# Rescheduling of the per-image mean matmul and of the vector engine's chunk sums, and a new word type for the window-row copies

A Trainium2 kernel in raw Bass, reviewed for correctness before it was run.

## The reference

~~~python
import numpy as np
import jax
import jax.numpy as jnp
def _softmax(x, axis=-1):
    return jax.nn.softmax(x, axis=axis)
def _gelu(x):
    return jax.nn.gelu(x, approximate=True)
def _silu(x):
    return jax.nn.silu(x)
def _sigmoid(x):
    return jax.nn.sigmoid(x)
def _layernorm(x, axis=-1, eps=1e-5):
    m = jnp.mean(x, axis=axis, keepdims=True)
    v = jnp.var(x, axis=axis, keepdims=True)
    return (x - m) / jnp.sqrt(v + eps)
def _scatter_add(tgt, idx, src, axis=0):
    return tgt.at[idx].add(src)
def _segment_sum(src, seg, n):
    return jax.ops.segment_sum(src, seg, n)
kernel_name = 'mk_conv_preact_d1_conv_nchw32_f22e5e'
def setup_inputs(seed: int = 0):
    np.random.seed(seed)
    _w = jnp.asarray
    def _rec_inputs():
        import jax
        import jax.numpy as jnp
        _gk = jax.random.key(seed)
        x = -9.26e-05 + 0.9999 * jax.random.normal(jax.random.fold_in(_gk, 1), (8, 32, 384, 384), jnp.float32)
        return x
    x = _rec_inputs()
    def _L0_conv_setup():
        import jax, jax.numpy as jnp
        import numpy as np
        from jax import lax
        def ste_sign(t):
            return t + lax.stop_gradient(jnp.sign(t) - t)
        key = jax.random.key(seed)
        kx, kw = jax.random.split(key)
        x = jax.random.normal(kx, (8, 32, 384, 384), dtype=jnp.float32)
        W = jax.random.normal(kw, (32, 32, 3, 3), dtype=jnp.float32)
        return {'x': x, 'W': W}
    _L0_conv_all = _L0_conv_setup()
    _L0_conv_in = {k: v for k, v in _L0_conv_all.items() if k in ('W', )}
    del _L0_conv_all
    return {
        "x": x,
        "L0_conv_W": _L0_conv_in["W"],
    }
def reference(x, L0_conv_W):
    import jax
    import jax.numpy as jnp
    def _L0_conv_ref(x, W):
        import jax, jax.numpy as jnp
        import numpy as np
        from jax import lax
        def ste_sign(t):
            return t + lax.stop_gradient(jnp.sign(t) - t)
        xb = ste_sign(x)
        wb = ste_sign(W)
        out = lax.conv_general_dilated(xb, wb, window_strides=(1, 1), padding=[(1, 1), (1, 1)], dimension_numbers=('NCHW', 'OIHW', 'NCHW'))
        return out
    def _gn(v, G=16, eps=1e-5):
        B_, C_, H_, W_ = v.shape
        g = v.reshape(B_, G, C_ // G, H_, W_)
        m = jnp.mean(g, axis=(2, 3, 4), keepdims=True)
        s = jnp.var(g, axis=(2, 3, 4), keepdims=True)
        return ((g - m) / jnp.sqrt(s + eps)).reshape(v.shape)
    def _ln_c(v, eps=1e-6):
        m = jnp.mean(v, axis=1, keepdims=True)
        s = jnp.var(v, axis=1, keepdims=True)
        return (v - m) / jnp.sqrt(s + eps)
    def _ln_t(v, eps=1e-5):
        m = jnp.mean(v, axis=-1, keepdims=True)
        s = jnp.var(v, axis=-1, keepdims=True)
        return (v - m) / jnp.sqrt(s + eps)
    def _to_tokens(v):
        B_, C_, H_, W_ = v.shape
        return v.reshape(B_, C_, H_ * W_).transpose(0, 2, 1)
    def _from_tokens(t, like):
        B_, C_, H_, W_ = like.shape
        return t.transpose(0, 2, 1).reshape(B_, C_, H_, W_)
    x = x + _L0_conv_ref(_gn(x), L0_conv_W)
    return x
_drawn_inputs = setup_inputs
def setup_inputs(seed=0):
    import zlib
    import numpy as np
    out = dict(_drawn_inputs(seed))
    spreads = {}
    factors = {}
    for name, (base, spread) in spreads.items():
        noise = np.random.default_rng([zlib.crc32(name.encode()), seed]).standard_normal(out[name].shape)
        drawn = base * np.exp(spread * noise) if base else spread * noise
        out[name] = jnp.asarray(drawn.astype(out[name].dtype))
    for name, factor in factors.items():
        out[name] = (out[name] * factor).astype(out[name].dtype)
    return out
~~~

## The kernel before

This version passed the check below.

~~~python
from contextlib import ExitStack
import numpy as np
import concourse.bass as bass
from concourse import mybir
BATCH, CH, H, W = 8, 32, 384, 384
GROUP_CH = 2
TAPS = 3
ROWS = 128 // CH
BLOCKS = 4
CHUNKS = H // (ROWS * BLOCKS)
FREE = BLOCKS * W
TOTAL = BATCH * CHUNKS
UNROLL = 4
GROUPS = CHUNKS // UNROLL
RING = 32
RING_GROUPS = RING // UNROLL
LOAD_LAG = 2
WINDOWS = UNROLL
LEAD = 3
SETS = 2
BANK = 512
PITCH = W + 4
TILE = 64
MEAN_AT = 2
WINDOW_ROWS = ((0, 1, 2, -1), (4, 1, 2, 3))
OUT_ROWS = ((0, 1), (2, 3))
def build(nc, x, weights, same_group, out):
    F32, BF16, I32 = mybir.dt.float32, mybir.dt.bfloat16, mybir.dt.int32
    ACT, ALU, AX = mybir.ActivationFunctionType, mybir.AluOpType, mybir.AxisListType
    with ExitStack() as stack:
        sbuf = lambda name, shape, dt: stack.enter_context(nc.sbuf_tensor(name, shape, dt))
        sem = lambda name: stack.enter_context(nc.semaphore(name))
        ring = sbuf("ring", [128, RING, FREE], F32)
        win_a = sbuf("win_a", [128, WINDOWS * BLOCKS, PITCH], BF16)
        win_b = sbuf("win_b", [128, WINDOWS * BLOCKS, PITCH], BF16)
        raw_weights = sbuf("raw_weights", [128, 2 * TAPS * TILE], F32)
        sign_weights = sbuf("sign_weights", [128, 2 * TAPS * TILE], BF16)
        group_matrix = sbuf("group_matrix", [128, 128], F32)
        chunk_sums = sbuf("chunk_sums", [128, CHUNKS], F32)
        image_sum = sbuf("image_sum", [128, 1], F32)
        minus_mean = sbuf("minus_mean", [128, 1], F32)
        psum = [stack.enter_context(nc.psum_tensor(f"psum_{s}", [128, BLOCKS, BANK], F32)) for s in range(SETS)]
        loaded = [sem(f"loaded_{d}") for d in range(UNROLL)]
        stored = [sem(f"stored_{d}") for d in range(UNROLL)]
        constants_in = sem("constants_in")
        windows_zeroed = sem("windows_zeroed")
        summed = sem("summed")
        image_summed = sem("image_summed")
        group_summed = sem("group_summed")
        mean_taken = sem("mean_taken")
        signed = sem("signed")
        rows_copied = sem("rows_copied")
        row_above_ready = sem("row_above_ready")
        row_below_ready = sem("row_below_ready")
        convolved = sem("convolved")
        added = sem("added")
        words_a, words_b = win_a[:].bitcast(F32), win_b[:].bitcast(F32)
        r0, r3, most = slice(0, CH), slice(3 * CH, 4 * CH), slice(0, 3 * CH)
        SLOTS = WINDOWS * BLOCKS
        block = stack.enter_context(nc.Block())
        @block.sync
        def _(sp):
            def load(group, d, slot_group):
                sp.dma_start(ring[:, slot_group * UNROLL + d, :], x[group * UNROLL + d]).then_inc(loaded[d], 16)
            sp.dma_start(raw_weights[:], weights).then_inc(constants_in, 16)
            sp.dma_start(group_matrix[:], same_group).then_inc(constants_in, 16)
            def standing_alone(*waits):
                counts = [(semaphore, sp.to_reg(count)) for semaphore, count in waits]
                sp.wait_ge(constants_in, 32)
                for semaphore, count in counts:
                    sp.wait_ge(semaphore, count)
            def store(group, d):
                sp.dma_start(out[group * UNROLL + d],
                             ring[:, (group % RING_GROUPS) * UNROLL + d, :]).then_inc(stored[d], 16)
            def reload(group, d):
                standing_alone((stored[d], group * 16 + 16), (loaded[d], (group + RING_GROUPS) * 16))
                load(group + RING_GROUPS, d, group % RING_GROUPS)
            for d in range(UNROLL):
                load(0, d, 0)
            with sp.Fori(1, RING_GROUPS) as group:
                for d in range(UNROLL):
                    standing_alone((loaded[d], group * 16))
                    load(group, d, group)
            refills = BATCH * GROUPS - RING_GROUPS
            for d in range(UNROLL):
                sp.wait_ge(added, d + SETS + 1)
                store(0, d)
                if d >= LOAD_LAG:
                    sp.wait_ge(stored[d - LOAD_LAG], 16)
                    sp.wait_ge(loaded[d - LOAD_LAG], RING_GROUPS * 16)
                    load(RING_GROUPS, d - LOAD_LAG, 0)
            with sp.Fori(1, refills) as group:
                for d in range(UNROLL):
                    standing_alone((added, group * UNROLL + (d + SETS + 1)))
                    store(group, d)
                    if d >= LOAD_LAG:
                        reload(group, d - LOAD_LAG)
                    else:
                        reload(group - 1, d - LOAD_LAG + UNROLL)
            for d in range(UNROLL - LOAD_LAG, UNROLL):
                sp.wait_ge(stored[d], refills * 16)
                sp.wait_ge(loaded[d], (BATCH * GROUPS - 1) * 16)
                load(BATCH * GROUPS - 1, d, (refills - 1) % RING_GROUPS)
            with sp.Fori(refills, BATCH * GROUPS) as group:
                for d in range(UNROLL):
                    standing_alone((added, group * UNROLL + (d + SETS + 1)), (stored[d], group * 16))
                    store(group, d)
            for d in range(UNROLL):
                sp.wait_ge(stored[d], BATCH * GROUPS * 16)
        @block.vector
        def _(dve):
            def chunk_sum(group, column_group, d):
                dve.wait_ge(loaded[d], group * 16 + 16)
                nc.vector.tensor_reduce(chunk_sums[:, bass.ds(column_group * UNROLL + d, 1)],
                                        ring[:, (group % RING_GROUPS) * UNROLL + d, :],
                                        AX.X, ALU.add).then_inc(summed, 1)
            def image_total(image):
                dve.wait_ge(summed, (image + 1) * CHUNKS)
                nc.vector.tensor_reduce(image_sum[:], chunk_sums[:], AX.X, ALU.add).then_inc(image_summed, 1)
            def add(group, d):
                n = group * UNROLL + d
                slot = ring[:, (group % RING_GROUPS) * UNROLL + d, :].rearrange("p (k w) -> p k w", k=BLOCKS)
                dve.wait_ge(convolved, n + WINDOWS + 1)
                nc.vector.tensor_tensor(slot, psum[d % SETS][:, :, 0:W], slot, ALU.add).then_inc(added, 1)
            def rows_below(group, d, above=True):
                n = group * UNROLL + d
                k, end = d * BLOCKS, (d + 1) * BLOCKS
                dve.wait_ge(rows_copied, n + 1)
                if d > 0:
                    nc.vector.tensor_copy(win_b[r0, k - 1:end - 1], win_a[r0, k:end]).then_inc(row_below_ready, 1)
                else:
                    if above:
                        nc.vector.tensor_copy(win_b[r0, SLOTS - 1:SLOTS], win_a[r0, 0:1]).then_inc(row_below_ready, 1)
                    nc.vector.tensor_copy(win_b[r0, k:end - 1], win_a[r0, k + 1:end])
            def below_image():
                nc.vector.memset(win_b[r0, SLOTS - 1:SLOTS], 0).then_inc(row_below_ready, 1)
            def image(b, sum_next, sum_after):
                for d in range(LEAD):
                    rows_below(b * GROUPS, d, above=False)
                with dve.Fori(0, GROUPS - 1) as g:
                    for d in range(UNROLL):
                        if d + LEAD < UNROLL:
                            rows_below(b * GROUPS + g, d + LEAD)
                        else:
                            rows_below(b * GROUPS + g + 1, d + LEAD - UNROLL)
                        add(b * GROUPS + g, d)
                        if sum_next:
                            chunk_sum((b + 1) * GROUPS + g + 1, g + 1, d)
                if sum_next:
                    image_total(b + 1)
                    dve.wait_ge(image_summed, b + 2)
                for d in range(UNROLL):
                    if d + LEAD < UNROLL:
                        rows_below(b * GROUPS + (GROUPS - 1), d + LEAD)
                    elif d + LEAD == UNROLL:
                        below_image()
                    add(b * GROUPS + (GROUPS - 1), d)
                    if sum_after:
                        chunk_sum((b + 2) * GROUPS, 0, d)
            dve.sem_inc(added, SETS)
            with dve.Fori(0, GROUPS) as g:
                for d in range(UNROLL):
                    chunk_sum(g, g, d)
            image_total(0)
            dve.wait_ge(image_summed, 1)
            for d in range(UNROLL):
                chunk_sum(GROUPS, 0, d)
            with dve.Fori(0, BATCH - 2) as b:
                image(b, True, True)
            image(BATCH - 2, True, False)
            image(BATCH - 1, False, False)
        @block.scalar
        def _(act):
            act.wait_ge(constants_in, 32)
            nc.scalar.activation(sign_weights[:], raw_weights[:], ACT.Sign).then_inc(signed, 1)
            act.wait_ge(windows_zeroed, 1)
            with act.Fori(0, BATCH) as b:
                act.wait_ge(signed, b * CHUNKS + 1)
                act.wait_ge(group_summed, b + 1)
                nc.scalar.activation(minus_mean[:], psum[0][:, 0, 0:1], ACT.Copy,
                                     scale=-1.0 / (GROUP_CH * H * W)).then_inc(mean_taken, 1)
                act.wait_ge(mean_taken, b + 1)
                with act.Fori(0, GROUPS) as g:
                    for d in range(UNROLL):
                        n = (b * GROUPS + g) * UNROLL + d
                        act.wait_ge(convolved, n + 1)
                        slot = ring[:, ((b * GROUPS + g) % RING_GROUPS) * UNROLL + d, :]
                        nc.scalar.activation(win_b[:, d * BLOCKS:(d + 1) * BLOCKS, 1:1 + W],
                                             slot.rearrange("p (k w) -> p k w", k=BLOCKS),
                                             ACT.Sign, bias=minus_mean[:]).then_inc(signed, 1)
                        act.wait_ge(signed, n + 2)
                        nc.scalar.copy(words_a[most, d * BLOCKS:(d + 1) * BLOCKS],
                                       words_b[most, d * BLOCKS:(d + 1) * BLOCKS]).then_inc(rows_copied, 1)
        @block.gpsimd
        def _(pool):
            nc.gpsimd.memset(words_b, 0)
            nc.gpsimd.memset(words_a, 0).then_inc(windows_zeroed, 1)
            def standing_alone(*waits):
                counts = [(semaphore, pool.to_reg(count)) for semaphore, count in waits]
                pool.wait_ge(windows_zeroed, 1)
                for semaphore, count in counts:
                    pool.wait_ge(semaphore, count)
            def rows_above(group, last):
                for d in range(UNROLL):
                    n = group * UNROLL + d
                    k, end = d * BLOCKS, (d + 1) * BLOCKS
                    standing_alone((signed, n + 2), (convolved, n + WINDOWS - 2))
                    if d < UNROLL - 1:
                        nc.gpsimd.tensor_copy(words_a[r3, k + 1:end + 1], words_b[r3, k:end]).then_inc(row_above_ready, 1)
                    else:
                        if last:
                            nc.gpsimd.memset(words_a[r3, 0:1], 0)
                        else:
                            nc.gpsimd.tensor_copy(words_a[r3, 0:1], words_b[r3, end - 1:end])
                        nc.gpsimd.tensor_copy(words_a[r3, k + 1:end], words_b[r3, k:end - 1]).then_inc(row_above_ready, 1)
            with pool.Fori(0, BATCH) as b:
                with pool.Fori(0, GROUPS - 1) as g:
                    rows_above(b * GROUPS + g, False)
                rows_above(b * GROUPS + (GROUPS - 1), True)
        @block.tensor
        def _(pe):
            def group_sum(image):
                pe.wait_ge(image_summed, image + 1)
                nc.tensor.matmul(psum[0][:, 0, 0:1], group_matrix[:], image_sum[:],
                                 start=True, stop=True).then_inc(group_summed, 1)
                pe.wait_ge(mean_taken, image + 1)
            def convolve(group, d):
                n = group * UNROLL + d
                pe.wait_ge(row_above_ready, n + 1)
                pe.wait_ge(row_below_ready, n + 1)
                for k in range(BLOCKS):
                    for dx in range(TAPS):
                        for tile, window in enumerate((win_a, win_b)):
                            at = (tile * TAPS + dx) * TILE
                            done = nc.tensor.matmul(
                                psum[d % SETS][tile * TILE:(tile + 1) * TILE, k, 0:W],
                                sign_weights[:, at:at + TILE], window[:, d * BLOCKS + k, dx:dx + W],
                                start=(dx == 0), stop=(dx == TAPS - 1))
                done.then_inc(convolved, 1)
            def image(b, mean_next):
                with pe.Fori(0, GROUPS - 1) as g:
                    for d in range(UNROLL):
                        pe.wait_ge(added, (b * GROUPS + g) * UNROLL + d + 1)
                        convolve(b * GROUPS + g, d)
                for d in range(UNROLL):
                    last = b * GROUPS + (GROUPS - 1)
                    pe.wait_ge(added, last * UNROLL + d + 1)
                    if mean_next and d == MEAN_AT:
                        group_sum(b + 1)
                    convolve(last, d)
            pe.sem_inc(convolved, WINDOWS)
            pe.wait_ge(constants_in, 32)
            pe.wait_ge(signed, 1)
            group_sum(0)
            with pe.Fori(0, BATCH - 1) as b:
                image(b, True)
            image(BATCH - 1, False)
def kernel(x, L0_conv_W):
    import concourse.bacc as bacc
    from concourse.bass_utils import run_bass_kernel_spmd
    xs = np.asarray(x).reshape(BATCH, CH, CHUNKS, BLOCKS, ROWS, W).transpose(0, 2, 4, 1, 3, 5)
    xs = np.ascontiguousarray(xs).reshape(TOTAL, 128, FREE)
    w = np.asarray(L0_conv_W)
    ws = np.zeros((ROWS, CH, 2, TAPS, 2, CH), w.dtype)
    for tile in range(2):
        for i, row in enumerate(WINDOW_ROWS[tile]):
            for o, out_row in enumerate(OUT_ROWS[tile]):
                dy = row - out_row + TAPS // 2
                if 0 <= dy < TAPS:
                    ws[i, :, tile, :, o, :] = w[:, :, dy, :].transpose(1, 2, 0)
    ws = ws.reshape(128, 2 * TAPS * TILE)
    group = (np.arange(128) % CH) // GROUP_CH
    same = (group[:, None] == group[None, :]).astype(np.float32)
    nc = bacc.Bacc("TRN2", target_bir_lowering=False, num_devices=1, dynamic_dma_scratch_size=1024)
    F32 = mybir.dt.float32
    x_in = nc.dram_tensor("x_chunks", xs.shape, F32, kind="ExternalInput").ap()
    w_in = nc.dram_tensor("weights", ws.shape, F32, kind="ExternalInput").ap()
    g_in = nc.dram_tensor("same_group", same.shape, F32, kind="ExternalInput").ap()
    o_out = nc.dram_tensor("out_chunks", xs.shape, F32, kind="ExternalOutput").ap()
    build(nc, x_in, w_in, g_in, o_out)
    result = run_bass_kernel_spmd(nc, [{"x_chunks": xs, "weights": ws, "same_group": same}], core_ids=[0])
    o = np.asarray(result.results[0]["out_chunks"]).reshape(BATCH, CHUNKS, ROWS, CH, BLOCKS, W)
    return np.ascontiguousarray(o.transpose(0, 3, 1, 4, 2, 5)).reshape(BATCH, CH, H, W)
~~~

## The change

The change aims to shorten the stall between images by issuing the next image's group-sum matmul one chunk earlier in the last group, so that ScalarE has its mean sooner. In the vector stream, the chunk sum of a later group moves ahead of the residual add, which fills time while the convolution finishes. The window-row copies now view pairs of bf16 signs as int32 words instead of fp32 words.

~~~diff
--- before.py
+++ after.py
@@ -20,9 +20,9 @@
 SETS = 2
 BANK = 512
 PITCH = W + 4
 TILE = 64
-MEAN_AT = 2
+MEAN_AT = 1
 WINDOW_ROWS = ((0, 1, 2, -1), (4, 1, 2, 3))
 OUT_ROWS = ((0, 1), (2, 3))
 def build(nc, x, weights, same_group, out):
     F32, BF16, I32 = mybir.dt.float32, mybir.dt.bfloat16, mybir.dt.int32
@@ -53,9 +53,9 @@
         row_above_ready = sem("row_above_ready")
         row_below_ready = sem("row_below_ready")
         convolved = sem("convolved")
         added = sem("added")
-        words_a, words_b = win_a[:].bitcast(F32), win_b[:].bitcast(F32)
+        words_a, words_b = win_a[:].bitcast(I32), win_b[:].bitcast(I32)
         r0, r3, most = slice(0, CH), slice(3 * CH, 4 * CH), slice(0, 3 * CH)
         SLOTS = WINDOWS * BLOCKS
         block = stack.enter_context(nc.Block())
         @block.sync
@@ -142,11 +142,11 @@
                         if d + LEAD < UNROLL:
                             rows_below(b * GROUPS + g, d + LEAD)
                         else:
                             rows_below(b * GROUPS + g + 1, d + LEAD - UNROLL)
-                        add(b * GROUPS + g, d)
                         if sum_next:
                             chunk_sum((b + 1) * GROUPS + g + 1, g + 1, d)
+                        add(b * GROUPS + g, d)
                 if sum_next:
                     image_total(b + 1)
                     dve.wait_ge(image_summed, b + 2)
                 for d in range(UNROLL):
~~~

## The check

The check is the build for the chip, then a run in the instruction-level simulator with its race detector on. The run must end, and the outputs must be finite and agree with the reference within bounds. The ways it can end:

A. it passes
B. a data race: two accesses to the same memory (SBUF, PSUM or DRAM) that nothing orders, a PSUM bank conflict among them
C. a semaphore race: a wait that different increments can meet, or an increment or clear that is not ordered with a wait and can change what the wait sees
D. deadlock or hang: instructions wait on each other for ever, whether the build finds the cycle, the simulator stops, or the run times out
E. NaN or inf turns up in an output or on the way
F. wrong values: finite, but they differ from the reference by more than the check allows
G. a read of memory that was never written or still holds another tile's data, or an access out of bounds
H. the build refuses the kernel: no space, an operand or instruction that the hardware rules do not allow, or a check of the builder such as low-precision accumulation
I. the chip stops the program with an error

## The review, before the run

**Mean matmul and `psum[0]` (least trusted).** `group_sum` writes `psum[0][:, 0, 0:1]`. `convolve(group, d)` writes `psum[d % SETS]`, and `add` reads `psum[d % SETS][:, :, 0:W]`. Even d therefore shares bank 0 of `psum[0]` with the mean.

The PE wait is `pe.wait_ge(added, last * UNROLL + d + 1)`. `dve.sem_inc(added, SETS)` starts the count at 2, so the wait before chunk n proves that adds through n-2 are done.

Take image 0, with CHUNKS = 24, GROUPS = 6 and last = 5.
- With `MEAN_AT = 2`, n = 22 and the wait is `added >= 23`. That is 21 adds, so add 20, the last reader of `psum[0]`, is finished.
- With `MEAN_AT = 1`, n = 21 and the wait is `added >= 22`. That is 20 adds, so only add 19 (`psum[1]`) is proven finished. Chunk 20's result is still in `psum[0]`.

Other edges that might order add 20 before the matmul:
- `pe.wait_ge(image_summed, image + 1)`: DVE issues `image_total(b + 1)` before the last-group loop, so this increment precedes add 20.
- `row_below_ready` and `row_above_ready`: PE last waited on these for chunk 20, before add 20.
- `mean_taken` is awaited only after the matmul.

In the other direction, add 20 waits `convolved >= 25`. The last matmul of `convolve(5, 0)` meets that, and it is issued before the mean matmul. `rows_copied` for chunk 23 also carries no edge from the mean.

Both instructions are therefore released by the end of convolution 20, and nothing orders them. PE writes column 0 of a bank that DVE is reading. ScalarE's read for `minus_mean` falls in the same unordered interval. If the matmul wins, output column 0 of block 0 receives a group sum in place of a convolution value. The same happens in each of the first seven images.

The initial `group_sum(0)` is safe, because ScalarE reads the mean and PE waits `mean_taken` before any convolution.

**Chunk sum before add.** `chunk_sum` for group G+7 now precedes `add(G, d)`. Its load is `reload(G-1, d)`.
- For d = 0 and 1, SP issues it after adds (G-1, 2) and (G-1, 3).
- For d = 2 and 3, SP issues it after adds (G, 0) and (G, 1), or, for G = 40, already after add (39, 3).

All of these adds precede the moved sum on DVE, so there is no cycle. For G = 0, group 7 is in the initial ring fill. `summed` still receives 24 increments per image before `image_total`. `chunk_sums` columns 0–3 are rewritten only after the `image_summed` wait.

**Deadlock through the earlier mean.** While PE waits on `mean_taken`, ScalarE needs signs through chunk 23. Sign 23 needs `convolved >= 24`, which is convolution 19, already complete. ScalarE then reaches the mean with no dependence on convolution 21. No cycle.

**int32 words.** If ScalarE's copy went through fp32, large integers could round. Each half word is 0, 0x3F80 or 0xBF80, so every word is a multiple of 128 with magnitude at most 2^31. That needs at most 24 significant bits. For example, 0xBF803F80 is -0x407FC080, which spans bits 30 to 7. A conversion both ways would be exact. The word at the right pad, 0x00003F80, is a subnormal in the fp32 view and a plain 16256 as int32. The width stays 194 words, and memset of 0 is the same bytes.

**Unchanged and safe.** The `loaded` and `stored` waits, window initialisation, matmul shapes (N = 384, one bank) and `start` flags are untouched. No shape or allocation changes, so a build refusal would have to come from the int32 copies, which look legal.

The race detector should report the PE write against the DVE read of `psum[0]` before any output is compared. Wrong values are what would follow if it did not.

A 3%, B 87%, C 1%, D 2%, E 0.5%, F 4%, G 0.5%, H 1.5%, I 0.5%

Forecast: B

## The result

The version failed with a data race.

~~~text
PsumBankConflict: PSUM bank conflict (core 0): DVE READ(psum_0) and the earlier PE WRITE(psum_0) both use PSUM bank 0, partitions 0-31, and nothing orders them: the earlier instruction is PE instruction #506 and engine DVE is only synchronized with PE instructions through #505. Two engines may not access one 2048-byte PSUM bank within the same 32-partition quadrant at the same time, reads included and whether or not their bytes overlap (here partitions 0-127 on PE and 0-127 on DVE): the bank is one single-ported RAM per partition and the hardware does not arbitrate. On trn2 the NEFF runs to completion and NRT reports TRAINIUM_NC_ERROR_TYPE_PSUM_COLLISION (NRT_EXEC_COMPLETED_WITH_ERR, code 1004), a colliding read can return corrupted data and a colliding Activation or DVE write is mostly dropped; measured for every pairing of a PE write, an Activation read or write and a DVE read or write in one block, clean across quadrants and across banks. Order the two with a semaphore wait, or put them on different banks. (neuron-cc's scheduler fences such pairs, in a pass concourse does not run; Tile serializes the accesses to each PSUM bank.)
Prior Instruction I-1416 :  PE Matmult wait:S[image_summed]>=R[PE_tmp_1413] out=[dt.float32@psum_0_set:[[2048, 128], [1, 1]]] in=[dt.float32@image_sum_set:[[1, 128], [1, 1]], dt.float32@group_matrix_set:[[128, 128], [1, 128]]] start_tensor_calc=True stop_tensor_calc=True tile_size=(128, 128) tile_position=(0, 0)  update:S[group_summed]++1
Current Instruction I-685 : DVE TensorTensor out=[dt.float32@ring_set:R[DVE_tmp_694][[49152, 128], [1, 1536]]] in=[dt.float32@psum_0_set:[[2048, 128], [512, 4], [1, 384]], dt.float32@ring_set:R[DVE_tmp_694][[49152, 128], [1, 1536]]] op=AluOpType.add  update:S[added]++1
~~~

## The repair

A later version passed the same check. Against the failing version:

~~~diff
--- before.py
+++ after.py
@@ -177,7 +177,7 @@
             with act.Fori(0, BATCH) as b:
                 act.wait_ge(signed, b * CHUNKS + 1)
                 act.wait_ge(group_summed, b + 1)
-                nc.scalar.activation(minus_mean[:], psum[0][:, 0, 0:1], ACT.Copy,
+                nc.scalar.activation(minus_mean[:], psum[MEAN_AT % SETS][:, 0, 0:1], ACT.Copy,
                                      scale=-1.0 / (GROUP_CH * H * W)).then_inc(mean_taken, 1)
                 act.wait_ge(mean_taken, b + 1)
                 with act.Fori(0, GROUPS) as g:
@@ -221,7 +221,7 @@
         def _(pe):
             def group_sum(image):
                 pe.wait_ge(image_summed, image + 1)
-                nc.tensor.matmul(psum[0][:, 0, 0:1], group_matrix[:], image_sum[:],
+                nc.tensor.matmul(psum[MEAN_AT % SETS][:, 0, 0:1], group_matrix[:], image_sum[:],
                                  start=True, stop=True).then_inc(group_summed, 1)
                 pe.wait_ge(mean_taken, image + 1)
             def convolve(group, d):
~~~

## Which parts matter

Each of these was run through the same check:

- only the part of the repair at lines 180 to 180 (from `nc.scalar.activation(minus_mean[:], psum[0][:, 0, 0:1], ACT.Copy,`) of the failing version: read memory that it had not written, or went out of bounds ("RuntimeError: Attempt to read data for psum tensor psum_1 (id: 2) accessed memory that's uninitialized")
- only the part of the repair at lines 224 to 224 (from `nc.tensor.matmul(psum[0][:, 0, 0:1], group_matrix[:], image_sum[:],`) of the failing version: read memory that it had not written, or went out of bounds ("RuntimeError: Attempt to read data for psum tensor psum_0 (id: 1) accessed memory that's uninitialized")

## Why

The fault comes from `MEAN_AT = 1` while the mean still lives in `psum[0]`. The matmul `nc.tensor.matmul(psum[0][:, 0, 0:1], group_matrix[:], image_sum[:],` relies on the wait in front of the chunk it precedes, `pe.wait_ge(added, last * UNROLL + d + 1)`. DVE starts that semaphore with `dve.sem_inc(added, SETS)`, so the wait before chunk n proves that adds through n-2 are done. Chunk n-2 uses the same set as chunk n. The wait therefore frees `psum[d % SETS]` and does not show that the add of chunk n-1, in the other set, is done.

In image 0, CHUNKS is 24, GROUPS is 6 and `last` is 5.
- With `MEAN_AT = 2` the mean stands before chunk 22. The wait is `added >= 23`, so add 20 is done. Add 20 is the last reader of `psum[0]` before that point.
- With `MEAN_AT = 1` it stands before chunk 21. The wait is `added >= 22`, so the adds proven done stop at 19, a reader of `psum[1]`. Chunk 20's result may still lie unread in `psum[0]`.

Add 20 waits `convolved >= 25`. The count starts at 4, so chunk 20's last matmul satisfies it. The mean matmul is the next matmul on PE after that one. Its other wait, on `image_summed`, is met by an increment that DVE makes before add 20. Nothing puts the add before the mean matmul or after it.

The tool's numbers fit. If only matmuls are counted, from 1, the first `group_sum(0)` is one. Chunks 0 to 20 are 21 × 4 × 3 × 2 = 504 more, which gives 505. The mean matmul is then #506, and DVE is synchronized with PE only through #505. The printed pair agrees: a PE Matmult from `image_sum` and `group_matrix` waiting on `image_summed`, and the DVE add reading `psum_0`. How the tool numbers instructions is inferred from this match.

The repair places the mean in `psum[MEAN_AT % SETS]`, which is `psum[1]`. The existing wait `added >= 22` then covers the last reader of that set, add 19. PE does not write chunk 21 into `psum[1]` until `pe.wait_ge(mean_taken, image + 1)` is met. Add 20 reads the other PSUM tensor, so neither the mean write nor ScalarE's read of it meets add 20 there. This removes the conflict by giving the mean a buffer that is already proven free. It does not merely silence the report.

The matmul line moves the conflicting PE write. The activation line makes ScalarE read from the same place. The part runs show that the two must go together: either line alone leaves the writer and reader on different tensors, and the run stops on an uninitialized read, of `psum_1` with only the activation line and of `psum_0` with only the matmul line. Those runs do not show what the race detector would have said later.

The int32 view of the window words and the chunk sum placed ahead of the add are both still present in the version that passed. Neither causes the fault. Restoring `MEAN_AT = 2` while keeping those two changes should also order the pair by the arithmetic above; not run.

The evidence does not settle whether ScalarE's mean read would have been reported against add 20 as well, since the first conflict ended the run. Nor does it show which values would have come out.

## On a chip

It would do harm on a chip whenever the two accesses overlap: the Trainium skill's PSUM page says that a PE write meeting a VectorE read in one bank and quadrant is not arbitrated, ends with error 1004 and can return wrong data. By the code there is a second harm: a mean matmul that lands before add 20 reads column 0 puts a group sum into the output. Once their other waits are met, both instructions can start at the end of the same convolution, so overlap is plausible, but no run on a chip is shown.

## The review in hindsight

The review was right in both the letter and the cause. The deciding step was turning the wait into a set of finished adds: "only add 19 (`psum[1]`) is proven finished. Chunk 20's result is still in `psum[0]`." It then tried `image_summed`, the row semaphores, `mean_taken` and `rows_copied` as possible hidden edges, dismissed the first three by their position in program order and noted that `rows_copied` carries no edge from the mean.

The tool's report names exactly this pair, with DVE synchronized up to the matmul just before the mean. The review also cleared the int32 view and the moved chunk sum with arithmetic, and the repaired version passed with both kept. No real flaw shows in the steps that the runs can test.

## What to carry to other kernels

When a borrowed buffer is used at a position in a double-buffered loop, the wait at that position may free only one of the sets. After moving such a use by one step, recompute which reader the wait proves finished, subtracting any initial increment of the semaphore, and check that it is the last earlier reader of the set being borrowed. Tie the set index to the position, as `MEAN_AT % SETS` does, and change the writer and the reader together. PSUM must be ordered by bank and quadrant, so one borrowed column conflicts with a read of the whole bank.
